# A change to a kernel

A Trainium2 kernel in Tile. Each change is traced through the code before it is run; then its result is given, and at the end why.

## The inputs

From the reference program:

~~~python
kernel_name = 'mk_prb_d1_jaxref_r8_040e68'
_drawn_inputs = setup_inputs
def setup_inputs(seed: int=0):
    np.random.seed(seed)
    _w = jnp.asarray
    def _L0_attn_setup():
        import jax, jax.numpy as jnp
        import numpy as np
        from jax import lax
        B, L, H = (2, 128, 256)
        E, N, TR, K = (512, 16, 128, 4)
        key = jax.random.key(seed)
        ks = jax.random.split(key, 10)
        s = lambda d: 1.0 / np.sqrt(d)
        return {'input_states': jax.random.normal(ks[0], (B, L, H), jnp.float32), 'W_in': jax.random.normal(ks[1], (H, 2 * E), jnp.float32) * s(H), 'conv_kernel': jax.random.normal(ks[2], (E, 1, K), jnp.float32) * s(K), 'conv_bias': jax.random.normal(ks[3], (E,), jnp.float32) * 0.01, 'W_x': jax.random.normal(ks[4], (E, TR + 2 * N), jnp.float32) * s(E), 'W_dt': jax.random.normal(ks[5], (TR, E), jnp.float32) * s(TR), 'b_dt': jax.random.normal(ks[6], (E,), jnp.float32) * 0.01, 'W_out': jax.random.normal(ks[7], (E, H), jnp.float32) * s(E), 'A_log': jax.random.uniform(ks[8], (E, N), jnp.float32, 0.0, 2.0), 'D': jax.random.normal(ks[9], (E,), jnp.float32)}
    _L0_attn_in = _L0_attn_setup()
    def _L0_ffn_setup():
        import jax, jax.numpy as jnp
        import numpy as np
        B, S, H, E, K, I = (2, 128, 256, 32, 8, 96)
        key = jax.random.key(seed)
        ks = jax.random.split(key, 5)
        scaled = lambda k, shp, fan: jax.random.normal(k, shp, jnp.float32) * fan ** (-0.5)
        return {'hidden_states': jax.random.normal(ks[0], (B, S, H), jnp.float32), 'router_w': scaled(ks[1], (E, H), H), 'w_gate': scaled(ks[2], (E, H, I), H), 'w_up': scaled(ks[3], (E, H, I), H), 'w_down': scaled(ks[4], (E, I, H), I)}
    _L0_ffn_in = _L0_ffn_setup()
    _d = {'L0_attn_input_states': _L0_attn_in['input_states'], 'L0_attn_W_in': _L0_attn_in['W_in'], 'L0_attn_conv_kernel': _L0_attn_in['conv_kernel'], 'L0_attn_conv_bias': _L0_attn_in['conv_bias'], 'L0_attn_W_x': _L0_attn_in['W_x'], 'L0_attn_W_dt': _L0_attn_in['W_dt'], 'L0_attn_b_dt': _L0_attn_in['b_dt'], 'L0_attn_W_out': _L0_attn_in['W_out'], 'L0_attn_A_log': _L0_attn_in['A_log'], 'L0_attn_D': _L0_attn_in['D'], 'L0_ffn_router_w': _L0_ffn_in['router_w'], 'L0_ffn_w_gate': _L0_ffn_in['w_gate'], 'L0_ffn_w_up': _L0_ffn_in['w_up'], 'L0_ffn_w_down': _L0_ffn_in['w_down']}
    _x0 = _d['L0_attn_input_states']
    _d['L0_attn_input_states'] = jax.random.normal(jax.random.fold_in(jax.random.key(seed), 1), (16, 256, 256), dtype=_x0.dtype)
    del _x0
    return _d
def setup_inputs(seed=0):
    import zlib
    import numpy as np
    out = dict(_drawn_inputs(seed))
    spreads = {}
    factors = {'L0_attn_conv_bias': 8.0, 'L0_attn_b_dt': 22.201}
    for name, (base, spread) in spreads.items():
        noise = np.random.default_rng([zlib.crc32(name.encode()), seed]).standard_normal(out[name].shape)
        drawn = base * np.exp(spread * noise) if base else spread * noise
        out[name] = jnp.asarray(drawn.astype(out[name].dtype))
    for name, factor in factors.items():
        out[name] = (out[name] * factor).astype(out[name].dtype)
    return out
~~~

## The kernel

This version passes the check below.

~~~python
from contextlib import ExitStack
import concourse.bass as bass
import concourse.tile as tile
from concourse import mybir
from concourse.bass import ts
from concourse.masks import make_identity
from concourse._compat import with_exitstack
F32 = mybir.dt.float32
AF = mybir.ActivationFunctionType
ALU = mybir.AluOpType
AX = mybir.AxisListType
PSUM = bass.MemoryType.PSUM
DRAM = bass.MemoryType.DRAM
@with_exitstack
def mamba_moe_kernel(
    ctx: ExitStack,
    tc: tile.TileContext,
    x: bass.AP,
    w_in: bass.AP,
    conv_k: bass.AP,
    conv_b: bass.AP,
    w_x: bass.AP,
    w_dt: bass.AP,
    b_dt: bass.AP,
    w_out: bass.AP,
    a_log: bass.AP,
    d_skip: bass.AP,
    router_w: bass.AP,
    w_gate: bass.AP,
    w_up: bass.AP,
    w_down: bass.AP,
    out: bass.AP,
):
    nc = tc.nc
    P = 128
    B, L, H = x.shape
    E = w_in.shape[1] // 2
    N = a_log.shape[1]
    TR = w_dt.shape[0]
    KC = conv_k.shape[2]
    NE, _, I = w_gate.shape
    HC = H // P
    EC = E // P
    TB = 2
    TT = TB * L
    NT = B // TB
    SUB = TT // P
    FC = NE * I // P
    NG = 4
    GROUPS = N // NG
    FPG = FC // TB // GROUPS
    REP = P // NE
    CPR = FC // REP
    TOPK = 8
    EPS = 1e-5
    xf = x.rearrange("b l h -> (b l) h")
    of = out.rearrange("b l h -> (b l) h")
    const = ctx.enter_context(tc.tile_pool(name="const", bufs=1))
    p1 = ctx.enter_context(tc.tile_pool(name="p1", bufs=1))
    p2 = ctx.enter_context(tc.tile_pool(name="p2", bufs=2))
    p3 = ctx.enter_context(tc.tile_pool(name="p3", bufs=3))
    dram = ctx.enter_context(tc.tile_pool(name="dram", bufs=2, space=DRAM))
    ps_m = ctx.enter_context(tc.tile_pool(name="ps_m", bufs=2, space=PSUM))
    ps_f = ctx.enter_context(tc.tile_pool(name="ps_f", bufs=4, space=PSUM))
    ps_a = ctx.enter_context(tc.tile_pool(name="ps_a", bufs=1, space=PSUM))
    def load_x(t):
        xt = p2.tile([P, SUB, H], F32, tag="xt", name=f"xt_{t}")
        nc.sync.dma_start(xt, xf[ts(t, TT), :].rearrange("(s p) h -> p s h", p=P))
        return xt
    xts = {0: load_x(0)}
    win_sb = const.tile([P, HC, 2 * E], F32, name="win_sb")
    for j in range(2):
        nc.sync.dma_start(
            win_sb[:, :, ts(j, E)], w_in[:, ts(j, E)].rearrange("(c p) e -> p c e", p=P)
        )
    small = const.tile([P, EC, KC + 3 + N], F32, name="small")
    with nc.allow_non_contiguous_dma(reason="per-feature vectors"):
        nc.scalar.dma_start(
            small[:, :, 0:KC], conv_k.rearrange("(c p) o k -> p c (o k)", p=P)
        )
        for i, v in enumerate((conv_b, b_dt, d_skip)):
            nc.scalar.dma_start(
                small[:, :, KC + i : KC + i + 1],
                v.rearrange("(c p o) -> p c o", p=P, o=1),
            )
        nc.scalar.dma_start(
            small[:, :, KC + 3 :], a_log.rearrange("(c p) n -> p c n", p=P)
        )
    cw = small[:, :, 0:KC]
    cb = small[:, :, KC : KC + 1]
    bdt = small[:, :, KC + 1 : KC + 2]
    dsk = small[:, :, KC + 2 : KC + 3]
    rw_sb = const.tile([NE, H], F32, name="rw_sb")
    nc.sync.dma_start(rw_sb, router_w)
    wx_sb = const.tile([P, EC, TR + 2 * N], F32, name="wx_sb")
    nc.sync.dma_start(wx_sb, w_x.rearrange("(c p) d -> p c d", p=P))
    wdt_sb = const.tile([TR, E], F32, name="wdt_sb")
    nc.sync.dma_start(wdt_sb, w_dt)
    wout_sb = const.tile([P, EC, H], F32, name="wout_sb")
    nc.sync.dma_start(wout_sb, w_out.rearrange("(c p) h -> p c h", p=P))
    wg_sb = const.tile([P, HC, NE, I], F32, name="wg_sb")
    wu_sb = const.tile([P, HC, NE, I], F32, name="wu_sb")
    wd_sb = const.tile([P, FC, H], F32, name="wd_sb")
    wd_v = w_down.rearrange("e i h -> (e i) h").rearrange("(c p) h -> p c h", p=P)
    EPL = 8
    CPL = EPL * I // P
    for j in range(NE // EPL):
        for dst, src in ((wg_sb, w_gate), (wu_sb, w_up)):
            for hc in range(HC):
                nc.sync.dma_start(
                    dst[:, hc, ts(j, EPL), :],
                    src[ts(j, EPL), ts(hc, P), :].rearrange("e p i -> p e i"),
                )
        nc.sync.dma_start(wd_sb[:, ts(j, CPL), :], wd_v[:, ts(j, CPL), :])
    wg_v = wg_sb.rearrange("p c e i -> p c (e i)")
    wu_v = wu_sb.rearrange("p c e i -> p c (e i)")
    ident = const.tile([P, P], F32, name="ident")
    make_identity(nc, ident)
    eps_sb = const.tile([P, 1], F32, name="eps_sb")
    nc.gpsimd.memset(eps_sb, EPS)
    sel = const.tile([P, CPR * P], F32, name="sel")
    nc.gpsimd.memset(sel, 1.0)
    for r in range(REP):
        rows = sel[r * NE : (r + 1) * NE, :]
        for base, sign in ((0, 1), (I - 1, -1)):
            nc.gpsimd.affine_select(
                out=rows,
                in_=rows,
                compare_op=ALU.is_ge,
                fill=0.0,
                base=base + sign * r * CPR * P,
                pattern=[[sign, CPR * P]],
                channel_multiplier=-sign * I,
            )
    a_sb = const.tile([P, EC, N], F32, name="a_sb")
    nc.scalar.activation(a_sb, small[:, :, KC + 3 :], AF.Exp)
    nc.vector.tensor_scalar_mul(a_sb, a_sb, -1.0)
    decays = []
    for i in range(2):
        da = const.tile([P, NG, L], F32, name=f"da_{i}")
        nc.gpsimd.memset(da, 0.0)
        decays.append(da)
    rwT = const.tile([P, HC, NE], F32, name="rwT")
    pr = ps_m.tile([P, 512], F32, tag="mm", name="pr")
    for hc in range(HC):
        nc.tensor.transpose(
            pr[:, ts(hc, NE)], rw_sb[:, ts(hc, P)], ident[:NE, :NE]
        )
    nc.scalar.copy(rwT.rearrange("p c e -> p (c e)"), pr[:, : HC * NE])
    def prologue(t):
        if t + 1 < NT:
            xts[t + 1] = load_x(t + 1)
        xt = xts[t]
        st = p2.tile([P, SUB, 6], F32, tag="st", name=f"st_{t}")
        mv = p2.tile([P, SUB, 2], F32, tag="mv", name=f"mv_{t}")
        for s in range(SUB):
            nc.vector.bn_stats(st[:, s, :], xt[:, s, :])
            nc.vector.bn_aggr(mv[:, s, :], st[:, s, :])
        rstd = p2.tile([P, SUB, 1], F32, tag="rstd", name=f"rstd_{t}")
        nc.scalar.activation(rstd, mv[:, :, 1:2], AF.Sqrt, bias=eps_sb)
        nc.vector.reciprocal(rstd, rstd)
        xn = p1.tile([P, SUB, H], F32, tag="tmp", name=f"xn_{t}")
        for s in range(SUB):
            nc.vector.tensor_scalar(
                xn[:, s, :], xt[:, s, :], mv[:, s, 0:1], rstd[:, s, :],
                ALU.subtract, ALU.mult,
            )
        xnT = p2.tile([P, HC, TT], F32, tag="xnT", name=f"xnT_{t}")
        for hc in range(HC):
            pt = ps_m.tile([P, 512], F32, tag="mm", name=f"pt_{t}_{hc}")
            for s in range(SUB):
                nc.tensor.transpose(pt[:, ts(s, P)], xn[:, s, ts(hc, P)], ident)
            nc.scalar.copy(xnT[:, hc, :], pt)
        pl = ps_m.tile([P, SUB, NE], F32, tag="mm", name=f"pl_{t}")
        for s in range(SUB):
            for hc in range(HC):
                nc.tensor.matmul(
                    pl[:, s, :], xnT[:, hc, ts(s, P)], rwT[:, hc, :],
                    start=(hc == 0), stop=(hc == HC - 1),
                )
        nmax = p2.tile([P, SUB], F32, tag="nmax", name=f"nmax_{t}")
        nc.vector.tensor_reduce(nmax, pl, AX.X, ALU.max, negate=True)
        pe = p2.tile([P, SUB, NE], F32, tag="pe", name=f"pe_{t}")
        for s in range(SUB):
            nc.scalar.activation(
                pe[:, s, :], pl[:, s, :], AF.Exp, bias=nmax[:, s : s + 1]
            )
        top = p2.tile([P, SUB, TOPK], F32, tag="top", name=f"top_{t}")
        rest = p2.tile([P, SUB, NE], F32, tag="rest", name=f"rest_{t}")
        for s in range(SUB):
            nc.vector.max(top[:, s, :], pe[:, s, :])
            nc.vector.match_replace(rest[:, s, :], top[:, s, :], pe[:, s, :], -1.0)
        nc.vector.scalar_tensor_tensor(
            rest, rest, 0.0, pe, op0=ALU.is_lt, op1=ALU.mult
        )
        tot = p2.tile([P, SUB], F32, tag="tot", name=f"tot_{t}")
        nc.vector.tensor_reduce(tot, rest, AX.X, ALU.add)
        nc.vector.reciprocal(tot, tot)
        wr = p1.tile([P, SUB, REP, NE], F32, tag="wr", name=f"wr_{t}")
        for s in range(SUB):
            nc.vector.tensor_scalar(
                wr[:, s, :, :],
                rest[:, s : s + 1, :].to_broadcast([P, REP, NE]),
                tot[:, s : s + 1], None, ALU.mult,
            )
        pw = ps_m.tile([P, 512], F32, tag="mm", name=f"pw_{t}")
        for s in range(SUB):
            nc.tensor.transpose(
                pw[:, ts(s, P)], wr[:, s, :, :].rearrange("p r e -> p (r e)"), ident
            )
        wT = p2.tile([P, TT], F32, tag="wT", name=f"wT_{t}")
        nc.scalar.copy(wT, pw)
        return xnT, wT
    def experts(t, xnT, wT, acc, chunks):
        for c in chunks:
            pg = ps_f.tile([P, TT], F32, tag="ff", name=f"pg_{t}_{c}")
            pu = ps_f.tile([P, TT], F32, tag="ff", name=f"pu_{t}_{c}")
            for hc in range(HC):
                nc.tensor.matmul(
                    pg, wg_v[:, hc, ts(c, P)], xnT[:, hc, :],
                    start=(hc == 0), stop=(hc == HC - 1),
                )
            for hc in range(HC):
                nc.tensor.matmul(
                    pu, wu_v[:, hc, ts(c, P)], xnT[:, hc, :],
                    start=(hc == 0), stop=(hc == HC - 1),
                )
            r = c // CPR
            pv = ps_f.tile([P, TT], F32, tag="ff", name=f"pv_{t}_{c}")
            nc.tensor.matmul(
                pv, sel[r * NE : (r + 1) * NE, ts(c % CPR, P)], wT[r * NE : (r + 1) * NE, :],
                start=True, stop=True,
            )
            g = p2.tile([P, TT], F32, tag="g", name=f"g_{t}_{c}")
            nc.scalar.activation(g, pg, AF.Silu)
            nc.vector.tensor_mul(g, pu, g)
            h = p2.tile([P, TT], F32, tag="h", name=f"h_{t}_{c}")
            nc.vector.tensor_mul(h, pv, g)
            for hc in range(HC):
                nc.tensor.matmul(
                    acc[hc], wd_sb[:, c, ts(hc, P)], h,
                    start=(c == 0), stop=(c == FC - 1),
                )
    def head(b, xnT):
        xs = xnT[:, :, ts(b % TB, L)]
        cv = p1.tile([P, EC, L], F32, tag="cv", name=f"cv_{b}")
        for q in range(EC // 2):
            ph = ps_m.tile([P, 2, L], F32, tag="mm", name=f"ph_{b}_{q}")
            for j in range(2):
                for hc in range(HC):
                    nc.tensor.matmul(
                        ph[:, j, :], win_sb[:, hc, ts(2 * q + j, P)], xs[:, hc, :],
                        start=(hc == 0), stop=(hc == HC - 1),
                    )
            for j in range(2):
                c = 2 * q + j
                nc.scalar.activation(
                    cv[:, c, :], ph[:, j, :], AF.Identity,
                    bias=cb[:, c, :], scale=cw[:, c, KC - 1 : KC],
                )
                for k in range(1, KC):
                    nc.vector.scalar_tensor_tensor(
                        cv[:, c, k:], ph[:, j, : L - k], cw[:, c, KC - 1 - k : KC - k],
                        cv[:, c, k:], op0=ALU.mult, op1=ALU.add,
                    )
        hs = p1.tile([P, EC, L], F32, tag="hs", name=f"hs_{b}")
        nc.scalar.activation(hs, cv, AF.Silu)
        pbc = ps_m.tile([2 * N, L], F32, tag="mm", name=f"pbc_{b}")
        for c in range(EC):
            nc.tensor.matmul(
                pbc, wx_sb[:, c, TR:], hs[:, c, :], start=(c == 0), stop=(c == EC - 1)
            )
        bc = p1.tile([2 * N, L], F32, tag="bc", name=f"bc_{b}")
        nc.scalar.copy(bc, pbc)
        bcd = dram.tile([2 * N, L], F32, tag="bcd", name=f"bcd_{b}")
        nc.sync.dma_start(bcd, bc)
        pd = ps_m.tile([TR, L], F32, tag="mm", name=f"pd_{b}")
        for c in range(EC):
            nc.tensor.matmul(
                pd, wx_sb[:, c, :TR], hs[:, c, :], start=(c == 0), stop=(c == EC - 1)
            )
        dt = p1.tile([TR, L], F32, tag="dt", name=f"dt_{b}")
        nc.scalar.copy(dt, pd)
        dts = p2.tile([P, EC, L], F32, tag="dts", name=f"dts_{b}")
        for q in range(EC // 2):
            pv = ps_m.tile([P, 2, L], F32, tag="mm", name=f"pdt_{b}_{q}")
            for j in range(2):
                c = 2 * q + j
                nc.tensor.matmul(
                    pv[:, j, :], wdt_sb[:, ts(c, P)], dt, start=True, stop=True
                )
            for j in range(2):
                c = 2 * q + j
                nc.scalar.activation(
                    dts[:, c, :], pv[:, j, :], AF.Identity, bias=bdt[:, c, :]
                )
        z = p1.tile([P, EC, L], F32, tag="cv", name=f"z_{b}")
        w1 = p1.tile([P, EC, L], F32, tag="tmp", name=f"w1_{b}")
        nc.scalar.activation(z, dts, AF.Abs)
        nc.scalar.activation(z, z, AF.Exp, scale=-1.0)
        nc.vector.tensor_scalar(w1, z, 1.0, 1.0, ALU.add, ALU.subtract)
        nc.gpsimd.tensor_sub(w1, z, w1)
        nc.scalar.activation(z, z, AF.Ln, bias=1.0)
        nc.gpsimd.tensor_add(w1, w1, z)
        nc.vector.scalar_tensor_tensor(
            dts, dts, 0.0, w1, op0=ALU.max, op1=ALU.add
        )
        dtu = p2.tile([P, EC, L], F32, tag="dtu", name=f"dtu_{b}")
        nc.gpsimd.tensor_mul(dtu, dts, hs)
        y = p3.tile([P, EC, L], F32, tag="y", name=f"y_{b}")
        for c in range(EC):
            nc.vector.tensor_scalar_mul(y[:, c, :], hs[:, c, :], dsk[:, c, :])
        return bcd, dts, dtu, y
    def scans(b, g, bcd, dts, dtu, y):
        reps = []
        for i, nm in enumerate(("br", "cr")):
            rep = p2.tile([P, NG, L], F32, tag=nm, name=f"{nm}_{b}_{g}")
            rows = bcd[i * N + g * NG : i * N + (g + 1) * NG, :]
            nc.sync.dma_start(
                rep.rearrange("p n l -> p (n l)"),
                rows.rearrange("n l -> (n l)").partition_broadcast(P),
            )
            reps.append(rep)
        br, cr = reps
        for c in range(EC):
            da = decays[c % 2]
            for j in range(NG):
                nc.scalar.activation(
                    da[:, j, 1:], dts[:, c, 1:], AF.Exp,
                    scale=a_sb[:, c, g * NG + j : g * NG + j + 1],
                )
            st = p2.tile([P, NG, L], F32, tag="state", name=f"state_{b}_{g}_{c}")
            nc.gpsimd.tensor_mul(
                st, br, dtu[:, c : c + 1, :].to_broadcast([P, NG, L])
            )
            flat = st.rearrange("p n l -> p (n l)")
            nc.vector.tensor_tensor_scan(
                flat, da.rearrange("p n l -> p (n l)"), flat, 0.0,
                op0=ALU.mult, op1=ALU.add,
            )
            nc.vector.tensor_mul(st, st, cr)
            nc.vector.tensor_add(st[:, 0:2, :], st[:, 0:2, :], st[:, 2:4, :])
            for j in range(2):
                nc.vector.tensor_add(y[:, c, :], y[:, c, :], st[:, j, :])
    def gate(b, xnT, y):
        xs = xnT[:, :, ts(b % TB, L)]
        for q in range(EC // 2):
            pg = ps_m.tile([P, 2, L], F32, tag="mm", name=f"pgate_{b}_{q}")
            for j in range(2):
                for hc in range(HC):
                    nc.tensor.matmul(
                        pg[:, j, :], win_sb[:, hc, E + (2 * q + j) * P : E + (2 * q + j + 1) * P],
                        xs[:, hc, :],
                        start=(hc == 0), stop=(hc == HC - 1),
                    )
            sg = p2.tile([P, 2, L], F32, tag="sg", name=f"sg_{b}_{q}")
            nc.scalar.activation(sg, pg, AF.Silu)
            nc.vector.tensor_mul(y[:, ts(q, 2), :], y[:, ts(q, 2), :], sg)
    def finish(t, acc, ys):
        oT = p1.tile([P, HC, TT], F32, tag="tmp", name=f"oT_{t}")
        for hc in range(HC):
            nc.scalar.copy(oT[:, hc, :], acc[hc])
        for s in range(SUB):
            y = ys[s * P // L]
            lo = s * P % L
            po = ps_m.tile([P, H], F32, tag="mm", name=f"po_{t}_{s}")
            for c in range(EC):
                nc.tensor.matmul(
                    po, y[:, c, lo : lo + P], wout_sb[:, c, :], start=(c == 0), stop=False
                )
            for hc in range(HC):
                nc.tensor.matmul(
                    po[:, ts(hc, P)], oT[:, hc, ts(s, P)], ident,
                    start=False, stop=(hc == HC - 1),
                )
            o = p2.tile([P, H], F32, tag="o", name=f"o_{t}_{s}")
            nc.vector.tensor_add(o, po, xts[t][:, s, :])
            nc.sync.dma_start(of[t * TT + s * P : t * TT + (s + 1) * P, :], o)
    tiles = {0: prologue(0)}
    heads = {0: head(0, tiles[0][0])}
    for b in range(B):
        t, i = divmod(b, TB)
        xnT, wT = tiles[t]
        if i == 0:
            acc = [
                ps_a.tile([P, TT], F32, tag=f"acc{hc}", name=f"acc_{t}_{hc}")
                for hc in range(HC)
            ]
        for g in range(GROUPS):
            scans(b, g, *heads[b])
            first = (i * GROUPS + g) * FPG
            experts(t, xnT, wT, acc, range(first, first + FPG))
            if g == 1 and b + 1 < B:
                if i == TB - 1:
                    tiles[t + 1] = prologue(t + 1)
                heads[b + 1] = head(b + 1, tiles[(b + 1) // TB][0])
        gate(b, xnT, heads[b][3])
        if i == TB - 1:
            finish(t, acc, [heads[b - TB + 1 + k][3] for k in range(TB)])
_INS = [
    'L0_attn_input_states', 'L0_attn_W_in', 'L0_attn_conv_kernel', 'L0_attn_conv_bias',
    'L0_attn_W_x', 'L0_attn_W_dt', 'L0_attn_b_dt', 'L0_attn_W_out', 'L0_attn_A_log',
    'L0_attn_D', 'L0_ffn_router_w', 'L0_ffn_w_gate', 'L0_ffn_w_up', 'L0_ffn_w_down',
]
_OUTS = [((16, 256, 256), 'float32')]
def kernel(**inputs):
    import numpy as _np
    import concourse.bacc as _bacc
    import concourse.tile as _tile
    from concourse import mybir as _mybir
    from concourse.bass_utils import run_bass_kernel_spmd as _run
    nc = _bacc.Bacc("TRN2", target_bir_lowering=False, num_devices=1)
    arrays, args = {}, []
    for name in _INS:
        a = _np.ascontiguousarray(inputs[name])
        arrays[f"in_{name}_dram"] = a
        args.append(nc.dram_tensor(f"in_{name}_dram", a.shape, _mybir.dt.from_np(a.dtype), kind="ExternalInput").ap())
    for i, (shape, dtype) in enumerate(_OUTS):
        dt = _mybir.dt.from_np(_np.dtype(dtype))
        args.append(nc.dram_tensor(f"out_{i}_dram", shape, dt, kind="ExternalOutput").ap())
    with _tile.TileContext(nc) as tc:
        mamba_moe_kernel(tc, *args)
    r = _run(nc, [arrays], core_ids=[0])
    got = tuple(r.results[0][f"out_{i}_dram"] for i in range(len(_OUTS)))
    return got[0]
~~~

## The check

Each version is built for the chip and then run in the instruction-level simulator with its race detector on. The run must end, and the outputs must be finite and agree with the reference within bounds. A version can fail by a data race, a semaphore race, a deadlock, NaN or inf, wrong values, a read of memory that it has not written, or a refusal by the build. The simulator fills memory that was never written with NaN and refuses most reads of bytes that still belong to an earlier tile. Tile gives a tile its slot at its first write; tiles of one tag take their slots in the order in which the code first writes them, while other ready work may be reordered; a deadlock over slots is found when the kernel is built.

## Change 1, to the kernel above

~~~diff
--- before.py
+++ after.py
@@ -1,3 +1,4 @@
+from collections import defaultdict
 from contextlib import ExitStack
 import concourse.bass as bass
 import concourse.tile as tile
@@ -11,6 +12,15 @@
 AX = mybir.AxisListType
 PSUM = bass.MemoryType.PSUM
 DRAM = bass.MemoryType.DRAM
+class Plan:
+    def __init__(self):
+        self.slots = defaultdict(list)
+    def at(self, slot, rank, fn, *args):
+        self.slots[slot].append((rank, len(self.slots[slot]), fn, args))
+    def issue(self):
+        for slot in sorted(self.slots):
+            for _, _, fn, args in sorted(self.slots[slot], key=lambda e: e[:2]):
+                fn(*args)
 @with_exitstack
 def mamba_moe_kernel(
     ctx: ExitStack,
@@ -45,12 +55,15 @@
     TT = TB * L
     NT = B // TB
     SUB = TT // P
+    SPS = L // P
     FC = NE * I // P
     NG = 4
+    NH = 2
     GROUPS = N // NG
-    FPG = FC // TB // GROUPS
-    REP = P // NE
-    CPR = FC // REP
+    UNITS = GROUPS * EC
+    EPG = NE // GROUPS
+    CPG = FC // GROUPS
+    PAIRS = CPG // 2
     TOPK = 8
     EPS = 1e-5
     xf = x.rearrange("b l h -> (b l) h")
@@ -60,14 +73,18 @@
     p2 = ctx.enter_context(tc.tile_pool(name="p2", bufs=2))
     p3 = ctx.enter_context(tc.tile_pool(name="p3", bufs=3))
     dram = ctx.enter_context(tc.tile_pool(name="dram", bufs=2, space=DRAM))
-    ps_m = ctx.enter_context(tc.tile_pool(name="ps_m", bufs=2, space=PSUM))
+    ps_d = ctx.enter_context(tc.tile_pool(name="ps_d", bufs=3, space=PSUM))
     ps_f = ctx.enter_context(tc.tile_pool(name="ps_f", bufs=4, space=PSUM))
     ps_a = ctx.enter_context(tc.tile_pool(name="ps_a", bufs=1, space=PSUM))
+    ctx.enter_context(tc.manual_schedule())
+    live = {}
     def load_x(t):
         xt = p2.tile([P, SUB, H], F32, tag="xt", name=f"xt_{t}")
         nc.sync.dma_start(xt, xf[ts(t, TT), :].rearrange("(s p) h -> p s h", p=P))
-        return xt
-    xts = {0: load_x(0)}
+        live["xt", t] = xt
+    load_x(0)
+    rw_sb = const.tile([NE, H], F32, name="rw_sb")
+    nc.sync.dma_start(rw_sb, router_w)
     win_sb = const.tile([P, HC, 2 * E], F32, name="win_sb")
     for j in range(2):
         nc.sync.dma_start(
@@ -90,182 +107,194 @@
     cb = small[:, :, KC : KC + 1]
     bdt = small[:, :, KC + 1 : KC + 2]
     dsk = small[:, :, KC + 2 : KC + 3]
-    rw_sb = const.tile([NE, H], F32, name="rw_sb")
-    nc.sync.dma_start(rw_sb, router_w)
     wx_sb = const.tile([P, EC, TR + 2 * N], F32, name="wx_sb")
     nc.sync.dma_start(wx_sb, w_x.rearrange("(c p) d -> p c d", p=P))
     wdt_sb = const.tile([TR, E], F32, name="wdt_sb")
     nc.sync.dma_start(wdt_sb, w_dt)
-    wout_sb = const.tile([P, EC, H], F32, name="wout_sb")
-    nc.sync.dma_start(wout_sb, w_out.rearrange("(c p) h -> p c h", p=P))
     wg_sb = const.tile([P, HC, NE, I], F32, name="wg_sb")
     wu_sb = const.tile([P, HC, NE, I], F32, name="wu_sb")
     wd_sb = const.tile([P, FC, H], F32, name="wd_sb")
     wd_v = w_down.rearrange("e i h -> (e i) h").rearrange("(c p) h -> p c h", p=P)
-    EPL = 8
-    CPL = EPL * I // P
-    for j in range(NE // EPL):
+    wout_sb = const.tile([P, EC, H], F32, name="wout_sb")
+    def load_experts(j):
         for dst, src in ((wg_sb, w_gate), (wu_sb, w_up)):
             for hc in range(HC):
                 nc.sync.dma_start(
-                    dst[:, hc, ts(j, EPL), :],
-                    src[ts(j, EPL), ts(hc, P), :].rearrange("e p i -> p e i"),
-                )
-        nc.sync.dma_start(wd_sb[:, ts(j, CPL), :], wd_v[:, ts(j, CPL), :])
+                    dst[:, hc, ts(j, EPG), :],
+                    src[ts(j, EPG), ts(hc, P), :].rearrange("e p i -> p e i"),
+                )
+        nc.sync.dma_start(wd_sb[:, ts(j, CPG), :], wd_v[:, ts(j, CPG), :])
     wg_v = wg_sb.rearrange("p c e i -> p c (e i)")
     wu_v = wu_sb.rearrange("p c e i -> p c (e i)")
     ident = const.tile([P, P], F32, name="ident")
     make_identity(nc, ident)
     eps_sb = const.tile([P, 1], F32, name="eps_sb")
     nc.gpsimd.memset(eps_sb, EPS)
-    sel = const.tile([P, CPR * P], F32, name="sel")
-    nc.gpsimd.memset(sel, 1.0)
-    for r in range(REP):
-        rows = sel[r * NE : (r + 1) * NE, :]
-        for base, sign in ((0, 1), (I - 1, -1)):
-            nc.gpsimd.affine_select(
-                out=rows,
-                in_=rows,
-                compare_op=ALU.is_ge,
-                fill=0.0,
-                base=base + sign * r * CPR * P,
-                pattern=[[sign, CPR * P]],
-                channel_multiplier=-sign * I,
-            )
     a_sb = const.tile([P, EC, N], F32, name="a_sb")
     nc.scalar.activation(a_sb, small[:, :, KC + 3 :], AF.Exp)
     nc.vector.tensor_scalar_mul(a_sb, a_sb, -1.0)
-    decays = []
-    for i in range(2):
-        da = const.tile([P, NG, L], F32, name=f"da_{i}")
-        nc.gpsimd.memset(da, 0.0)
-        decays.append(da)
     rwT = const.tile([P, HC, NE], F32, name="rwT")
-    pr = ps_m.tile([P, 512], F32, tag="mm", name="pr")
+    pr = ps_f.tile([P, 512], F32, tag="ff", name="pr")
     for hc in range(HC):
         nc.tensor.transpose(
             pr[:, ts(hc, NE)], rw_sb[:, ts(hc, P)], ident[:NE, :NE]
         )
     nc.scalar.copy(rwT.rearrange("p c e -> p (c e)"), pr[:, : HC * NE])
-    def prologue(t):
-        if t + 1 < NT:
-            xts[t + 1] = load_x(t + 1)
-        xt = xts[t]
-        st = p2.tile([P, SUB, 6], F32, tag="st", name=f"st_{t}")
-        mv = p2.tile([P, SUB, 2], F32, tag="mv", name=f"mv_{t}")
+    def norm(t):
+        xt = live["xt", t]
+        st = p1.tile([P, SUB, 6], F32, tag="st", name=f"st_{t}")
+        mv = p1.tile([P, SUB, 2], F32, tag="mv", name=f"mv_{t}")
         for s in range(SUB):
             nc.vector.bn_stats(st[:, s, :], xt[:, s, :])
+        for s in range(SUB):
             nc.vector.bn_aggr(mv[:, s, :], st[:, s, :])
-        rstd = p2.tile([P, SUB, 1], F32, tag="rstd", name=f"rstd_{t}")
+        rstd = p1.tile([P, SUB, 1], F32, tag="rstd", name=f"rstd_{t}")
         nc.scalar.activation(rstd, mv[:, :, 1:2], AF.Sqrt, bias=eps_sb)
         nc.vector.reciprocal(rstd, rstd)
-        xn = p1.tile([P, SUB, H], F32, tag="tmp", name=f"xn_{t}")
-        for s in range(SUB):
-            nc.vector.tensor_scalar(
-                xn[:, s, :], xt[:, s, :], mv[:, s, 0:1], rstd[:, s, :],
-                ALU.subtract, ALU.mult,
-            )
+        nmr = p1.tile([P, SUB, 1], F32, tag="nmr", name=f"nmr_{t}")
+        nc.vector.scalar_tensor_tensor(
+            nmr, mv[:, :, 0:1], -1.0, rstd, op0=ALU.mult, op1=ALU.mult
+        )
+        xn = p1.tile([P, SUB, H], F32, tag="cv", name=f"xn_{t}")
+        for s in range(SUB):
+            nc.scalar.activation(
+                xn[:, s, :], xt[:, s, :], AF.Identity, bias=nmr[:, s, :], scale=rstd[:, s, :]
+            )
+        live["xn", t] = xn
+    def turn(t):
+        xn = live.pop(("xn", t))
         xnT = p2.tile([P, HC, TT], F32, tag="xnT", name=f"xnT_{t}")
         for hc in range(HC):
-            pt = ps_m.tile([P, 512], F32, tag="mm", name=f"pt_{t}_{hc}")
+            pt = ps_f.tile([P, 512], F32, tag="ff", name=f"pt_{t}_{hc}")
             for s in range(SUB):
                 nc.tensor.transpose(pt[:, ts(s, P)], xn[:, s, ts(hc, P)], ident)
             nc.scalar.copy(xnT[:, hc, :], pt)
-        pl = ps_m.tile([P, SUB, NE], F32, tag="mm", name=f"pl_{t}")
+        live["xnT", t] = xnT
+    def route(t):
+        xnT = live["xnT", t]
+        pl = ps_f.tile([P, SUB, NE], F32, tag="ff", name=f"pl_{t}")
         for s in range(SUB):
             for hc in range(HC):
                 nc.tensor.matmul(
                     pl[:, s, :], xnT[:, hc, ts(s, P)], rwT[:, hc, :],
                     start=(hc == 0), stop=(hc == HC - 1),
                 )
-        nmax = p2.tile([P, SUB], F32, tag="nmax", name=f"nmax_{t}")
+        nmax = p1.tile([P, SUB], F32, tag="nmax", name=f"nmax_{t}")
         nc.vector.tensor_reduce(nmax, pl, AX.X, ALU.max, negate=True)
-        pe = p2.tile([P, SUB, NE], F32, tag="pe", name=f"pe_{t}")
+        pe = p1.tile([P, SUB, NE], F32, tag="pe", name=f"pe_{t}")
         for s in range(SUB):
             nc.scalar.activation(
                 pe[:, s, :], pl[:, s, :], AF.Exp, bias=nmax[:, s : s + 1]
             )
-        top = p2.tile([P, SUB, TOPK], F32, tag="top", name=f"top_{t}")
-        rest = p2.tile([P, SUB, NE], F32, tag="rest", name=f"rest_{t}")
+        live["pe", t] = pe
+    def choose(t):
+        pe = live.pop(("pe", t))
+        top = p1.tile([P, SUB, TOPK], F32, tag="top", name=f"top_{t}")
+        rest = p1.tile([P, SUB, NE], F32, tag="rest", name=f"rest_{t}")
         for s in range(SUB):
             nc.vector.max(top[:, s, :], pe[:, s, :])
+        for s in range(SUB):
             nc.vector.match_replace(rest[:, s, :], top[:, s, :], pe[:, s, :], -1.0)
         nc.vector.scalar_tensor_tensor(
             rest, rest, 0.0, pe, op0=ALU.is_lt, op1=ALU.mult
         )
-        tot = p2.tile([P, SUB], F32, tag="tot", name=f"tot_{t}")
-        nc.vector.tensor_reduce(tot, rest, AX.X, ALU.add)
+        tot = p1.tile([P, SUB, 1], F32, tag="tot", name=f"tot_{t}")
+        nc.vector.tensor_reduce(tot[:, :, 0], rest, AX.X, ALU.add)
         nc.vector.reciprocal(tot, tot)
-        wr = p1.tile([P, SUB, REP, NE], F32, tag="wr", name=f"wr_{t}")
-        for s in range(SUB):
-            nc.vector.tensor_scalar(
-                wr[:, s, :, :],
-                rest[:, s : s + 1, :].to_broadcast([P, REP, NE]),
-                tot[:, s : s + 1], None, ALU.mult,
-            )
-        pw = ps_m.tile([P, 512], F32, tag="mm", name=f"pw_{t}")
-        for s in range(SUB):
-            nc.tensor.transpose(
-                pw[:, ts(s, P)], wr[:, s, :, :].rearrange("p r e -> p (r e)"), ident
-            )
-        wT = p2.tile([P, TT], F32, tag="wT", name=f"wT_{t}")
-        nc.scalar.copy(wT, pw)
-        return xnT, wT
-    def experts(t, xnT, wT, acc, chunks):
-        for c in chunks:
-            pg = ps_f.tile([P, TT], F32, tag="ff", name=f"pg_{t}_{c}")
-            pu = ps_f.tile([P, TT], F32, tag="ff", name=f"pu_{t}_{c}")
-            for hc in range(HC):
-                nc.tensor.matmul(
-                    pg, wg_v[:, hc, ts(c, P)], xnT[:, hc, :],
-                    start=(hc == 0), stop=(hc == HC - 1),
-                )
-            for hc in range(HC):
-                nc.tensor.matmul(
-                    pu, wu_v[:, hc, ts(c, P)], xnT[:, hc, :],
-                    start=(hc == 0), stop=(hc == HC - 1),
-                )
-            r = c // CPR
-            pv = ps_f.tile([P, TT], F32, tag="ff", name=f"pv_{t}_{c}")
-            nc.tensor.matmul(
-                pv, sel[r * NE : (r + 1) * NE, ts(c % CPR, P)], wT[r * NE : (r + 1) * NE, :],
-                start=True, stop=True,
-            )
-            g = p2.tile([P, TT], F32, tag="g", name=f"g_{t}_{c}")
-            nc.scalar.activation(g, pg, AF.Silu)
-            nc.vector.tensor_mul(g, pu, g)
-            h = p2.tile([P, TT], F32, tag="h", name=f"h_{t}_{c}")
-            nc.vector.tensor_mul(h, pv, g)
-            for hc in range(HC):
-                nc.tensor.matmul(
-                    acc[hc], wd_sb[:, c, ts(hc, P)], h,
-                    start=(c == 0), stop=(c == FC - 1),
-                )
-    def head(b, xnT):
-        xs = xnT[:, :, ts(b % TB, L)]
-        cv = p1.tile([P, EC, L], F32, tag="cv", name=f"cv_{b}")
-        for q in range(EC // 2):
-            ph = ps_m.tile([P, 2, L], F32, tag="mm", name=f"ph_{b}_{q}")
+        nc.vector.tensor_mul(rest, rest, tot.to_broadcast([P, SUB, NE]))
+        pw = ps_f.tile([NE, SUB, P], F32, tag="ff", name=f"pw_{t}")
+        for s in range(SUB):
+            nc.tensor.transpose(pw[:, s, :], rest[:, s, :], ident)
+        wT = p1.tile([NE, TT], F32, tag="wT", name=f"wT_{t}")
+        nc.scalar.copy(wT, pw.rearrange("e s p -> e (s p)"))
+        wd = dram.tile([NE, TT], F32, tag="wd", name=f"wd_{t}")
+        nc.sync.dma_start(wd, wT)
+        live["wd", t] = wd
+    def spread(b, g):
+        t, i = divmod(b, TB)
+        wd = live["wd", t]
+        wr = p2.tile([P, CPG, L], F32, tag="wr", name=f"wr_{b}_{g}")
+        half = EPG // 2
+        for e in range(half):
+            lo, hi = e * I, (e + 1) * I
+            while lo < hi:
+                c, r = divmod(lo, P)
+                n = min(hi - lo, P - r)
+                nc.sync.dma_start(
+                    wr[r : r + n, c :: CPG // 2, :],
+                    wd[g * EPG + e : (g + 1) * EPG : half, ts(i, L)].partition_broadcast(n),
+                )
+                lo += n
+        live["wr", b, g] = wr
+    def gate_up(b, g, q):
+        t, i = divmod(b, TB)
+        xs = live["xnT", t][:, :, ts(i, L)]
+        ps = []
+        for nm, w in (("pg", wg_v), ("pu", wu_v)):
+            p = ps_f.tile([P, 2, L], F32, tag="ff", name=f"{nm}_{b}_{g}_{q}")
             for j in range(2):
+                c = g * CPG + 2 * q + j
                 for hc in range(HC):
                     nc.tensor.matmul(
-                        ph[:, j, :], win_sb[:, hc, ts(2 * q + j, P)], xs[:, hc, :],
+                        p[:, j, :], w[:, hc, ts(c, P)], xs[:, hc, :],
                         start=(hc == 0), stop=(hc == HC - 1),
                     )
+            ps.append(p)
+        nc.scalar.activation(ps[0], ps[0], AF.Silu)
+        live["gu", b, g, q] = ps
+    def weigh(b, g, q):
+        pg, pu = live.pop(("gu", b, g, q))
+        wr = live["wr", b, g]
+        a = p2.tile([P, 2, L], F32, tag="a", name=f"a_{b}_{g}_{q}")
+        nc.vector.tensor_mul(a, pg, wr[:, 2 * q : 2 * q + 2, :])
+        h = p2.tile([P, 2, L], F32, tag="h", name=f"h_{b}_{g}_{q}")
+        nc.vector.tensor_mul(h, pu, a)
+        live["h", b, g, q] = h
+    def down(b, g, q):
+        h = live.pop(("h", b, g, q))
+        if g == 0 and q == 0:
+            live["acc", b] = ps_a.tile([P, HC, L], F32, tag="acc", name=f"acc_{b}")
+        acc = live["acc", b]
+        for j in range(2):
+            c = g * CPG + 2 * q + j
+            for hc in range(HC):
+                nc.tensor.matmul(
+                    acc[:, hc, :], wd_sb[:, c, ts(hc, P)], h[:, j, :],
+                    start=(c == 0 and hc == 0), stop=(c == FC - 1), skip_group_check=True,
+                )
+    def project(b, q):
+        t, i = divmod(b, TB)
+        xs = live["xnT", t][:, :, ts(i, L)]
+        if q == 0:
+            live["cv", b] = p1.tile([P, EC, L], F32, tag="cv", name=f"cv_{b}")
+        cv = live["cv", b]
+        ph = ps_f.tile([P, 2, L], F32, tag="ff", name=f"ph_{b}_{q}")
+        for j in range(2):
+            for hc in range(HC):
+                nc.tensor.matmul(
+                    ph[:, j, :], win_sb[:, hc, ts(2 * q + j, P)], xs[:, hc, :],
+                    start=(hc == 0), stop=(hc == HC - 1),
+                )
+        for j in range(2):
+            c = 2 * q + j
+            nc.scalar.activation(
+                cv[:, c, :], ph[:, j, :], AF.Identity,
+                bias=cb[:, c, :], scale=cw[:, c, KC - 1 : KC],
+            )
+        for k in range(1, KC):
             for j in range(2):
                 c = 2 * q + j
-                nc.scalar.activation(
-                    cv[:, c, :], ph[:, j, :], AF.Identity,
-                    bias=cb[:, c, :], scale=cw[:, c, KC - 1 : KC],
-                )
-                for k in range(1, KC):
-                    nc.vector.scalar_tensor_tensor(
-                        cv[:, c, k:], ph[:, j, : L - k], cw[:, c, KC - 1 - k : KC - k],
-                        cv[:, c, k:], op0=ALU.mult, op1=ALU.add,
-                    )
-        hs = p1.tile([P, EC, L], F32, tag="hs", name=f"hs_{b}")
-        nc.scalar.activation(hs, cv, AF.Silu)
-        pbc = ps_m.tile([2 * N, L], F32, tag="mm", name=f"pbc_{b}")
+                nc.vector.scalar_tensor_tensor(
+                    cv[:, c, k:], ph[:, j, : L - k], cw[:, c, KC - 1 - k : KC - k],
+                    cv[:, c, k:], op0=ALU.mult, op1=ALU.add,
+                )
+    def activate(b):
+        hs = p2.tile([P, EC, L], F32, tag="hs", name=f"hs_{b}")
+        nc.scalar.activation(hs, live.pop(("cv", b)), AF.Silu)
+        live["hs", b] = hs
+    def params(b):
+        hs = live["hs", b]
+        pbc = ps_f.tile([2 * N, L], F32, tag="ff", name=f"pbc_{b}")
         for c in range(EC):
             nc.tensor.matmul(
                 pbc, wx_sb[:, c, TR:], hs[:, c, :], start=(c == 0), stop=(c == EC - 1)
@@ -274,129 +303,157 @@
         nc.scalar.copy(bc, pbc)
         bcd = dram.tile([2 * N, L], F32, tag="bcd", name=f"bcd_{b}")
         nc.sync.dma_start(bcd, bc)
-        pd = ps_m.tile([TR, L], F32, tag="mm", name=f"pd_{b}")
+        live["bcd", b] = bcd
+        pd = ps_f.tile([TR, L], F32, tag="ff", name=f"pd_{b}")
         for c in range(EC):
             nc.tensor.matmul(
                 pd, wx_sb[:, c, :TR], hs[:, c, :], start=(c == 0), stop=(c == EC - 1)
             )
         dt = p1.tile([TR, L], F32, tag="dt", name=f"dt_{b}")
         nc.scalar.copy(dt, pd)
+        live["dt", b] = dt
+    def steps(b):
+        hs, dt = live["hs", b], live.pop(("dt", b))
         dts = p2.tile([P, EC, L], F32, tag="dts", name=f"dts_{b}")
         for q in range(EC // 2):
-            pv = ps_m.tile([P, 2, L], F32, tag="mm", name=f"pdt_{b}_{q}")
+            pv = ps_f.tile([P, 2, L], F32, tag="ff", name=f"pdt_{b}_{q}")
             for j in range(2):
-                c = 2 * q + j
-                nc.tensor.matmul(
-                    pv[:, j, :], wdt_sb[:, ts(c, P)], dt, start=True, stop=True
+                nc.tensor.matmul(
+                    pv[:, j, :], wdt_sb[:, ts(2 * q + j, P)], dt, start=True, stop=True
                 )
             for j in range(2):
                 c = 2 * q + j
                 nc.scalar.activation(
-                    dts[:, c, :], pv[:, j, :], AF.Identity, bias=bdt[:, c, :]
-                )
-        z = p1.tile([P, EC, L], F32, tag="cv", name=f"z_{b}")
-        w1 = p1.tile([P, EC, L], F32, tag="tmp", name=f"w1_{b}")
-        nc.scalar.activation(z, dts, AF.Abs)
-        nc.scalar.activation(z, z, AF.Exp, scale=-1.0)
-        nc.vector.tensor_scalar(w1, z, 1.0, 1.0, ALU.add, ALU.subtract)
-        nc.gpsimd.tensor_sub(w1, z, w1)
-        nc.scalar.activation(z, z, AF.Ln, bias=1.0)
-        nc.gpsimd.tensor_add(w1, w1, z)
-        nc.vector.scalar_tensor_tensor(
-            dts, dts, 0.0, w1, op0=ALU.max, op1=ALU.add
-        )
-        dtu = p2.tile([P, EC, L], F32, tag="dtu", name=f"dtu_{b}")
-        nc.gpsimd.tensor_mul(dtu, dts, hs)
+                    dts[:, c, :], pv[:, j, :], AF.Softplus, bias=bdt[:, c, :]
+                )
+        live["dts", b] = dts
         y = p3.tile([P, EC, L], F32, tag="y", name=f"y_{b}")
         for c in range(EC):
-            nc.vector.tensor_scalar_mul(y[:, c, :], hs[:, c, :], dsk[:, c, :])
-        return bcd, dts, dtu, y
-    def scans(b, g, bcd, dts, dtu, y):
-        reps = []
-        for i, nm in enumerate(("br", "cr")):
-            rep = p2.tile([P, NG, L], F32, tag=nm, name=f"{nm}_{b}_{g}")
-            rows = bcd[i * N + g * NG : i * N + (g + 1) * NG, :]
-            nc.sync.dma_start(
-                rep.rearrange("p n l -> p (n l)"),
-                rows.rearrange("n l -> (n l)").partition_broadcast(P),
-            )
-            reps.append(rep)
-        br, cr = reps
-        for c in range(EC):
-            da = decays[c % 2]
-            for j in range(NG):
+            nc.scalar.activation(y[:, c, :], hs[:, c, :], AF.Copy, scale=dsk[:, c, :])
+        live["y", b] = y
+    def inputs(b):
+        hs = live["hs", b]
+        nc.gpsimd.tensor_mul(hs, live["dts", b], hs)
+    def fetch(b, g, i):
+        rep = p2.tile([P, NG, L], F32, tag="bc"[i] + "r", name=f"{'bc'[i]}r_{b}_{g}")
+        rows = live["bcd", b][i * N + g * NG : i * N + (g + 1) * NG, :]
+        nc.sync.dma_start(
+            rep.rearrange("p n l -> p (n l)"),
+            rows.rearrange("n l -> (n l)").partition_broadcast(P),
+        )
+        live["rep", b, g, i] = rep
+    def feed(b, g, c):
+        bu = p2.tile([P, NG, L], F32, tag="bu", name=f"bu_{b}_{g}_{c}")
+        nc.gpsimd.tensor_mul(
+            bu, live["rep", b, g, 0],
+            live["hs", b][:, c : c + 1, :].to_broadcast([P, NG, L]),
+        )
+        live["bu", b, g, c] = bu
+    def decay(b, g, c):
+        dts = live["dts", b]
+        das = []
+        for h in range(NG // NH):
+            da = ps_d.tile([P, NH, L], F32, tag="da", name=f"da_{b}_{g}_{c}_{h}")
+            nc.vector.memset(da[:, :, 0:1], 0.0)
+            for j in range(NH):
+                n = g * NG + h * NH + j
                 nc.scalar.activation(
-                    da[:, j, 1:], dts[:, c, 1:], AF.Exp,
-                    scale=a_sb[:, c, g * NG + j : g * NG + j + 1],
-                )
-            st = p2.tile([P, NG, L], F32, tag="state", name=f"state_{b}_{g}_{c}")
-            nc.gpsimd.tensor_mul(
-                st, br, dtu[:, c : c + 1, :].to_broadcast([P, NG, L])
-            )
-            flat = st.rearrange("p n l -> p (n l)")
+                    da[:, j, 1:], dts[:, c, 1:], AF.Exp, scale=a_sb[:, c, n : n + 1]
+                )
+            das.append(da)
+        live["da", b, g, c] = das
+    def scan(b, g, c):
+        bu = live.pop(("bu", b, g, c))
+        cr = live["rep", b, g, 1]
+        pr = p2.tile([P, NG, L], F32, tag="pr", name=f"pr_{b}_{g}_{c}")
+        for h, da in enumerate(live.pop(("da", b, g, c))):
+            flat = da.rearrange("p n l -> p (n l)")
             nc.vector.tensor_tensor_scan(
-                flat, da.rearrange("p n l -> p (n l)"), flat, 0.0,
+                flat, flat, bu[:, ts(h, NH), :].rearrange("p n l -> p (n l)"), 0.0,
                 op0=ALU.mult, op1=ALU.add,
             )
-            nc.vector.tensor_mul(st, st, cr)
-            nc.vector.tensor_add(st[:, 0:2, :], st[:, 0:2, :], st[:, 2:4, :])
-            for j in range(2):
-                nc.vector.tensor_add(y[:, c, :], y[:, c, :], st[:, j, :])
-    def gate(b, xnT, y):
-        xs = xnT[:, :, ts(b % TB, L)]
-        for q in range(EC // 2):
-            pg = ps_m.tile([P, 2, L], F32, tag="mm", name=f"pgate_{b}_{q}")
-            for j in range(2):
-                for hc in range(HC):
-                    nc.tensor.matmul(
-                        pg[:, j, :], win_sb[:, hc, E + (2 * q + j) * P : E + (2 * q + j + 1) * P],
-                        xs[:, hc, :],
-                        start=(hc == 0), stop=(hc == HC - 1),
-                    )
-            sg = p2.tile([P, 2, L], F32, tag="sg", name=f"sg_{b}_{q}")
-            nc.scalar.activation(sg, pg, AF.Silu)
-            nc.vector.tensor_mul(y[:, ts(q, 2), :], y[:, ts(q, 2), :], sg)
-    def finish(t, acc, ys):
-        oT = p1.tile([P, HC, TT], F32, tag="tmp", name=f"oT_{t}")
-        for hc in range(HC):
-            nc.scalar.copy(oT[:, hc, :], acc[hc])
-        for s in range(SUB):
-            y = ys[s * P // L]
-            lo = s * P % L
-            po = ps_m.tile([P, H], F32, tag="mm", name=f"po_{t}_{s}")
+            nc.vector.tensor_mul(pr[:, ts(h, NH), :], da, cr[:, ts(h, NH), :])
+        live["pr", b, g, c] = pr
+    def collect(b, g, c):
+        pr, y = live.pop(("pr", b, g, c)), live["y", b]
+        nc.gpsimd.tensor_add(pr[:, 0:2, :], pr[:, 0:2, :], pr[:, 2:4, :])
+        nc.gpsimd.tensor_add(pr[:, 0, :], pr[:, 0, :], pr[:, 1, :])
+        nc.gpsimd.tensor_add(y[:, c, :], y[:, c, :], pr[:, 0, :])
+    def gate(b, q):
+        t, i = divmod(b, TB)
+        xs, y = live["xnT", t][:, :, ts(i, L)], live["y", b]
+        pg = ps_f.tile([P, 2, L], F32, tag="ff", name=f"pgate_{b}_{q}")
+        for j in range(2):
+            for hc in range(HC):
+                nc.tensor.matmul(
+                    pg[:, j, :], win_sb[:, hc, E + (2 * q + j) * P : E + (2 * q + j + 1) * P],
+                    xs[:, hc, :],
+                    start=(hc == 0), stop=(hc == HC - 1),
+                )
+        nc.scalar.activation(pg, pg, AF.Silu)
+        nc.vector.tensor_mul(y[:, ts(q, 2), :], pg, y[:, ts(q, 2), :])
+    def keep(b):
+        oT = p1.tile([P, HC, L], F32, tag="oT", name=f"oT_{b}")
+        nc.scalar.copy(oT, live.pop(("acc", b)))
+        live["oT", b] = oT
+    def finish(b):
+        t, i = divmod(b, TB)
+        y, oT, xt = live.pop(("y", b)), live.pop(("oT", b)), live["xt", t]
+        po = ps_f.tile([P, SPS, H], F32, tag="ff", name=f"po_{b}")
+        for s in range(SPS):
             for c in range(EC):
                 nc.tensor.matmul(
-                    po, y[:, c, lo : lo + P], wout_sb[:, c, :], start=(c == 0), stop=False
-                )
-            for hc in range(HC):
-                nc.tensor.matmul(
-                    po[:, ts(hc, P)], oT[:, hc, ts(s, P)], ident,
-                    start=False, stop=(hc == HC - 1),
-                )
-            o = p2.tile([P, H], F32, tag="o", name=f"o_{t}_{s}")
-            nc.vector.tensor_add(o, po, xts[t][:, s, :])
-            nc.sync.dma_start(of[t * TT + s * P : t * TT + (s + 1) * P, :], o)
-    tiles = {0: prologue(0)}
-    heads = {0: head(0, tiles[0][0])}
+                    po[:, s, :], y[:, c, ts(s, P)], wout_sb[:, c, :],
+                    start=(c == 0), stop=False, skip_group_check=True,
+                )
+            for hc in range(HC):
+                nc.tensor.matmul(
+                    po[:, s, ts(hc, P)], oT[:, hc, ts(s, P)], ident,
+                    start=False, stop=(hc == HC - 1), skip_group_check=True,
+                )
+        o = p2.tile([P, SPS, H], F32, tag="o", name=f"o_{b}")
+        nc.vector.tensor_add(o, po, xt[:, ts(i, SPS), :])
+        nc.sync.dma_start(of[ts(b, L), :].rearrange("(s p) h -> p s h", p=P), o)
+    plan = Plan()
+    U = UNITS
+    for t in range(NT):
+        at = 2 * U * t - 2 * U
+        if t:
+            plan.at(at + 2, 0, load_x, t)
+        plan.at(at + 6, 60, norm, t)
+        plan.at(at + 8, 60, turn, t)
+        plan.at(at + 10, 60, route, t)
+        plan.at(at + 12, 60, choose, t)
+    for j in range(GROUPS):
+        plan.at(-U + 4, 90 + j, load_experts, j)
+    plan.at(-U + 8, 0, lambda: nc.sync.dma_start(wout_sb, w_out.rearrange("(c p) h -> p c h", p=P)))
     for b in range(B):
-        t, i = divmod(b, TB)
-        xnT, wT = tiles[t]
-        if i == 0:
-            acc = [
-                ps_a.tile([P, TT], F32, tag=f"acc{hc}", name=f"acc_{t}_{hc}")
-                for hc in range(HC)
-            ]
+        s = U * b
+        for q in range(2):
+            plan.at(s - U + 3, 60 + q, project, b, q)
+        plan.at(s - U + 5, 60, activate, b)
+        plan.at(s - U + 7, 60, params, b)
+        plan.at(s - U + 8, 60, steps, b)
+        plan.at(s - U + 9, 15, inputs, b)
         for g in range(GROUPS):
-            scans(b, g, *heads[b])
-            first = (i * GROUPS + g) * FPG
-            experts(t, xnT, wT, acc, range(first, first + FPG))
-            if g == 1 and b + 1 < B:
-                if i == TB - 1:
-                    tiles[t + 1] = prologue(t + 1)
-                heads[b + 1] = head(b + 1, tiles[(b + 1) // TB][0])
-        gate(b, xnT, heads[b][3])
-        if i == TB - 1:
-            finish(t, acc, [heads[b - TB + 1 + k][3] for k in range(TB)])
+            k = s + EC * g
+            plan.at(k - 5, 1, fetch, b, g, 0)
+            plan.at(k - 3, 1, fetch, b, g, 1)
+            plan.at(k - 4, 2, spread, b, g)
+            for c in range(EC):
+                plan.at(k + c - 2, 10, feed, b, g, c)
+                plan.at(k + c - 1, 20, decay, b, g, c)
+                plan.at(k + c, 30, scan, b, g, c)
+                plan.at(k + c + 1, 12, collect, b, g, c)
+            for q in range(PAIRS):
+                plan.at(k + q, 40, gate_up, b, g, q)
+                plan.at(k + q, 45, weigh, b, g, q)
+                plan.at(k + q + 1, 50, down, b, g, q)
+        for q in range(2):
+            plan.at(s + U + 3, 50 + q, gate, b, q)
+        plan.at(s + U, 51, keep, b)
+        plan.at(s + U + 7, 50, finish, b)
+    plan.issue()
 _INS = [
     'L0_attn_input_states', 'L0_attn_W_in', 'L0_attn_conv_kernel', 'L0_attn_conv_bias',
     'L0_attn_W_x', 'L0_attn_W_dt', 'L0_attn_b_dt', 'L0_attn_W_out', 'L0_attn_A_log',
~~~

### Trace

1. Hunks in order.
- `Plan`: sorts by slot, then rank, then insertion.
- Constants: SPS=2, NH=2, UNITS=16, EPG=8, CPG=6, PAIRS=3.
- Pools: `ps_d` 3 banks, `ps_f` 4, `ps_a` 1, plus `tc.manual_schedule()`.
- Loads: `load_experts` and `wout_sb` go into the plan; `sel` and `decays` are removed.
- Prologue: `norm`, `turn`, `route`, `choose`; `xn` shares tag `cv`; routing weights pass through DRAM `wd`.
- Experts: `spread`, `gate_up`, `weigh`, `down` per batch, with one `acc` bank.
- Head: `project`, `activate`, `params`, `steps` with `AF.Softplus`; `inputs` writes dts*hs into `hs`.
- Scan: `fetch`, `feed`, `decay` (PSUM `da`), `scan`, `collect`.
- Tail: `gate`, `keep`, `finish`, then the slot table.

2. PSUM space. `da` is 2*256*4 = 2048 bytes, one bank; 3+4+1 = 8 banks. `acc` is [128,2,256] fp32, also one bank. It fits exactly.

3. Is `acc` accumulation right with both hc halves in one bank? `start=(c == 0 and hc == 0)` clears the bits of the whole bank. The hc=1, c=0 matmul then finds clear bits and overwrites, which is the idiom in the Trainium skill, "PSUM — Partial Sum Buffer". In `finish`, s=1 starts only after s=0 has finished all its matmuls, so its clear loses nothing. This closes.

4. Does `spread` place the weights? half=4. e=0 gives chunk 0, rows 0..95. e=1 gives chunk 0, rows 96..127, then chunk 1, rows 0..63. e=2 gives chunk 1, rows 64..127, then chunk 2, rows 0..31. e=3 gives chunk 2, rows 32..127. The stride `c :: 3` adds the chunk 384 rows later, which is expert e+4, and the source step `half` names the same expert. Every byte of `wr` is written once.

5. Operands. The scan reads `flat` from PSUM and `bu` from SBUF. `weigh` reads `pg` with `wr`, then `pu` with `a`. `gate` reads `pg` with `y`. Each Vector instruction has one PSUM tensor input. GpSimd touches only `hs`, `bu`, `pr`, `y` and the reps, all SBUF. The scan needs zero decay at each state's first column: `memset(da[:, :, 0:1], 0.0)` writes both, and Exp writes 1..255. `nmr` is -mean*rstd, so Identity with scale rstd gives the old normalisation. `AF.Softplus` with the bias inside is mathematically the old log1p form; the Trainium skill does not say which set holds it.

6. Head lifetimes, s=16b. `cv_b` lives s-13..s-11, and `xn_t` 32t-26..32t-24. For t=1, `cv_1` ends at 5 and `xn_1` starts at 6. `hs_b` starts at s-11 and ends at feed slot s+13; `hs_{b+2}` starts at s+21. `dts_b` ends at s+14; its slot is reused at s+24. `y_b` ends at s+23, before even `y_{b+2}` at s+24. `acc_b` ends at s+16 rank 51, and the next starts at s+17. `bcd`, `wd`, `wr`, `oT`, `br` and `cr` close likewise: for `br`, the last feed is at k+1 and reuse is at k+3.

7. `bu`, 2 slots. Unit u is fed at slot u-2, rank 10, and scanned at u, rank 30. At slot u, feed(u+2) precedes scan(u), so three are wanted. The first write is on GpSimd and the releasing scan is on Vector. Can scan(u) run while GpSimd waits? Its `bu_u` is written, and `pr_u` needs collect(u-2), issued at slot u-1. With order kept only per engine, this is a stall, not by itself a cycle. A schedule in strict total order would already be stuck here.

8. `da`, 3 slots, two per unit. decay(u) is at slot u-1, rank 20, and scan(u) at slot u, rank 30. First trip: slot -1 takes `da_0_0` and `da_0_1`. Slot 0, rank 20: decay(1) takes the third slot with `da_1_0`, then writes `da_1_1`, which needs the slot of `da_0_0`.

9. Who frees `da_0_0`? Its last reader is `nc.vector.tensor_mul(pr[:, ts(h, NH), :], da, ...)` in scan(0), slot 0, rank 30. Who first writes `da_1_1`? `nc.vector.memset(da[:, :, 0:1], 0.0)`, rank 20. Both are on Vector, with the memset earlier in code. If Vector keeps the written order, the memset waits for a slot that only an instruction behind it can free. This is a cycle on one engine. Had the first write been the ScalarE Exp, it would only stall, as in step 7. A middle trip repeats it: at slot u, four live `da` tiles against three.

10. Could the scheduler lift scan(0) over the memset? Ordinary scheduling lets other ready work move, and scan(0) is ready: `bu_0`, `cr` and `da_0` are written. Then the build would get through. The change, however, enters `tc.manual_schedule()`, whose body is not printed; its name and the explicit slot and rank table indicate that issue order is taken as written. The verdict turns on this point.

11. `xt`, 2 slots. `load_x(2)` is at slot 34. `xt_0` is last read by `finish(1)` at 16+23 = 39, rank 50, on Vector. `load_x` sits on the sync queue, ahead of `fetch(2,2,0)` at 35. `feed(2,2,0)` at 38, rank 10, needs that fetch and precedes collect(37) at 38, rank 12, on GpSimd. scan(39) on Vector needs `pr_37` released by that collect, and precedes `finish(1)`. In written order that closes a second cycle: load_x, finish, scan, collect, feed, fetch, load_x. With reordering it too dissolves.

12. Remaining tags. `ps_f`: gate_up takes two tiles and weigh empties them at once; the others are emptied within their function. `h`: weigh at rank 45 precedes the prior down at rank 50, so two are live in two slots. `pr_u` ends at slot u+1, rank 12. `xnT_t` ends at 32t+35 and is reused at 32t+40. These close.

13. Weighing. Values, shapes, space and PSUM bits all close. The earliest fault is the fourth `da` tile at slot 0: under a kept Vector order it is stuck on every run, and the build would find it. The `xt` cycle would come later. The competing forecast is a pass, if `manual_schedule` still lets ready work overtake a blocked first write. A smaller risk is the builder's support of Softplus. A deadlock over slots is the likelier outcome.

Verdict before the run: it deadlocks (chance of passing: 35 in 100).

### Result

The version deadlocked.

~~~text
DeadlockException: Deadlock detected!
Tile da_0_0_1_1_310 (needed by I-311, InstMemset from kernel.py::357) is waiting for a slot of tag 'da' of pool 'ps_d' (bufs=3); all of that tag's slots are held by da_0_0_0_0_289, da_0_0_0_1_293, da_0_0_1_0_306.
Tile bu_0_0_2_304 (needed by I-305, InstTensorTensor from kernel.py::347) is waiting for a slot of tag 'bu' of pool 'p2' (bufs=2); all of that tag's slots are held by bu_0_0_0_283, bu_0_0_1_287.
Tile br_0_2_413 (needed by I-414, InstDMACopy from kernel.py::340) is waiting for a slot of tag 'br' of pool 'p2' (bufs=2); all of that tag's slots are held by br_0_0_272, br_0_1_285.
If the tiles on a line above must be live at the same time, raise bufs= for their tag or give some of them another tag.
  line 478, in kernel: with _tile.TileContext(nc) as tc:
~~~

## Trying a fix

Steps 8 and 9 found it: the message's `da_0_0_1_1_310`, needed by I-311, is their fourth tile against three holders, on Vector. Step 11's `xt` cycle is mended too; step 6 shows `y` needs two slots. The `bu` and `br` waits are stalls that scan(0) ends.

~~~diff
--- before.py
+++ after.py
@@ -80,5 +80,5 @@
     live = {}
     def load_x(t):
-        xt = p2.tile([P, SUB, H], F32, tag="xt", name=f"xt_{t}")
+        xt = p3.tile([P, SUB, H], F32, tag="xt", name=f"xt_{t}")
         nc.sync.dma_start(xt, xf[ts(t, TT), :].rearrange("(s p) h -> p s h", p=P))
         live["xt", t] = xt
@@ -328,5 +328,5 @@
                 )
         live["dts", b] = dts
-        y = p3.tile([P, EC, L], F32, tag="y", name=f"y_{b}")
+        y = p2.tile([P, EC, L], F32, tag="y", name=f"y_{b}")
         for c in range(EC):
             nc.scalar.activation(y[:, c, :], hs[:, c, :], AF.Copy, scale=dsk[:, c, :])
@@ -443,5 +443,5 @@
             for c in range(EC):
                 plan.at(k + c - 2, 10, feed, b, g, c)
-                plan.at(k + c - 1, 20, decay, b, g, c)
+                plan.at(k + c - 1, 35, decay, b, g, c)
                 plan.at(k + c, 30, scan, b, g, c)
                 plan.at(k + c + 1, 12, collect, b, g, c)
~~~

Rank 35 puts each decay behind the scan that frees the previous pair, so at most two `da` tiles are live. With three `xt` slots, load_x(2) no longer waits for finish(1). Both `xt` and `y` take 4096 bytes per partition, so exchanging their pools keeps the SBUF total. `y` is now tight: freed at s+23, taken at s+24. What remains is a refusal of Softplus, a race in the new DMAs, or a value fault that the deadlock hid. Chance of passing: 77 in 100.

The patched version passed the check.

The pass confirms that the whole patch builds and computes correctly; it was not run on a chip. It cures the deadlock and keeps three `da` slots, but gives up the overlap of one unit's decay with the previous unit's scan; delaying only the second half is another place to mend. The pool exchange was never tested alone. "stalls that scan(0) ends" is too short: `br` also needs feed(0,0,3), hence scan(1).

## Why change 1 failed

The deciding rule, from the check's text, is that a tile gets its slot at its first write. Under `manual_schedule` that write also keeps its place on its engine, which is inferred from the message. Before the change `decays` was two fixed tiles in SBUF, zeroed once, with no slot to wait for.

Recounted by the same rule, `xt` held a second fault: with two slots, `load_x(2)` waits for `finish(1)`, and `norm(2)`, which reads that load, stands ahead of `finish(1)` on Vector.

On a chip. The build stops while the instructions are being ordered, so no program exists and nothing reaches a chip.

The trace in hindsight. The forecast was right. Steps 8 and 9 decided it. Step 5 is false in two details. Its list of what GpSimd touches leaves out `dts`, which `nc.gpsimd.tensor_mul(hs, live["dts", b], hs)` reads, and the constants `eps_sb` and `ident`; all are in SBUF too. Many Vector instructions have no PSUM input at all, so it should say at most one. The conclusion stands. Step 9's aside about the ScalarE Exp holds only if the memset also leaves its place on Vector: a memset still ahead of scan(0) would need the same slot.

Step 10 rested on a guess about the unprinted `manual_schedule`. The result settles it: scan of unit 0 was not lifted over the memset. Step 7's doubt is settled too: its GpSimd feed waits, yet the Vector memset and a sync fetch of slot 3 were reached, so order is per engine.

Step 11's second cycle was never run by itself. Recounted, it holds, and a shorter one exists: `norm(2)` at slot 38, rank 60, needs `load_x(2)` and precedes `finish(1)` at 39 on Vector. The patched version has neither, since `xt` has three slots. It leaves `bu` at two slots and passes, which bears out step 7's reading of a stall.

To carry over. When a change fixes the order by hand under `manual_schedule`, count for each tag the tiles first written before the oldest one's last reader. If they outnumber the slots, none of them is freed before the oldest, and the blocked first write stands ahead of that reader on the same engine, as the memset does here, the build deadlocks. It also deadlocks if the reader waits, directly or through other instructions, for the blocked write itself, as in the shorter `xt` cycle, or for an instruction behind it, as in step 11; if no access to the oldest tile, read or write, stands behind the blocked write or waits in these ways, the wait is only a stall.
